# A change to a kernel

A Trainium2 kernel in raw Bass. Each change is traced through the code before it is run; then its result is given, and at the end why.

## The inputs

From the reference program:

~~~python
kernel_name = 'mk_gnn_ffn_d2_gnn_r32_83e154'
~~~

The reference program's inputs, by name, type and shape:

~~~text
x: float32 [3125, 256]
src: int32 [53125]
dst: int32 [53125]
edge_attr_32: float32 [53125, 32]
L0_gnn_Wq: float32 [256, 256]
L0_gnn_bq: float32 [256]
L0_gnn_Wk: float32 [256, 256]
L0_gnn_bk: float32 [256]
L0_gnn_Wv: float32 [256, 256]
L0_gnn_bv: float32 [256]
L0_gnn_Wo: float32 [256, 256]
L0_gnn_bo: float32 [256]
L0_ffn_Wr: float32 [256, 8]
L0_ffn_br: float32 [8]
L0_ffn_ln_g: float32 [8, 256]
L0_ffn_ln_b: float32 [8, 256]
L0_ffn_W1: float32 [8, 256, 1024]
L0_ffn_b1: float32 [8, 1024]
L0_ffn_W2: float32 [8, 1024, 256]
L0_ffn_b2: float32 [8, 256]
L1_gnn_W0: float32 [256, 256]
L1_gnn_a_src0: float32 [4, 64]
L1_gnn_a_dst0: float32 [4, 64]
L1_gnn_b0: float32 [256]
L1_gnn_W1: float32 [256, 256]
L1_gnn_a_src1: float32 [4, 64]
L1_gnn_a_dst1: float32 [4, 64]
L1_gnn_b1: float32 [256]
L1_ffn_sW1: float32 [256, 256]
L1_ffn_sb1: float32 [256]
L1_ffn_sW2: float32 [256, 128]
L1_ffn_sb2: float32 [128]
L1_ffn_sW3: float32 [128, 256]
L1_ffn_sb3: float32 [256]
L1_ffn_eW1: float32 [4, 256, 128]
L1_ffn_eb1: float32 [4, 128]
L1_ffn_eW2: float32 [4, 128, 64]
L1_ffn_eb2: float32 [4, 64]
L1_ffn_eW3: float32 [4, 64, 256]
L1_ffn_eb3: float32 [4, 256]
L1_ffn_gW: float32 [256, 4]
L1_ffn_gb: float32 [4]
~~~

## The kernel

This version passes the check below. Parts that the changes do not touch are left out, as marked.

~~~python
import concourse.bass as bass
from concourse import mybir
from contextlib import ExitStack
import numpy as np
F32, BF16, F16, I32 = mybir.dt.float32, mybir.dt.bfloat16, mybir.dt.float16, mybir.dt.int32
ALU, ACT, AX = mybir.AluOpType, mybir.ActivationFunctionType, mybir.AxisListType
P = 128
N_NODES, N_EDGES = 3125, 53125
NT = -(-N_NODES // P)
NPAD = NT * P
DUMMY = 15 * P
TABLE_ROWS = NPAD + P
# ... lines 13 to 15 left out
EX = ROWE // P
# ... lines 17 to 20 left out
SLOTS = 4
# ... lines 22 to 48 left out
    def sb(self, name, shape, dt=F32):
        return self.stack.enter_context(self.nc.sbuf_tensor(f"{self.name}_{name}", shape, dt))
    def ps(self, name, shape, dt=F32):
        return self.stack.enter_context(self.nc.psum_tensor(f"{self.name}_{name}", shape, dt))
    def sem(self, name):
        self.sems.append(self.nc.alloc_semaphore(name=f"{self.name}_{name}"))
        return self.sems[-1]
# ... lines 56 to 102 left out
        turn = [[m.ps(f"turn{i}{k}", [P, EX, P]) for k in range(3)] for i in range(2)]
# ... lines 104 to 108 left out
        edges_in, cut_done, cast_f, cast_b, valued, turned = (
            [m.sem(f"{x}{i}") for i in range(2)] for x in ("edges_in", "cut_done", "cast_f", "cast_b", "valued", "turned"))
# ... lines 111 to 170 left out
            def _(pe):
                for i in range(2):
                    for k in range(3):
                        if k < 2:
                            pe.wait_ge(cast_f[i], k + 1)
                        else:
                            pe.wait_ge(valued[i], 3)
                        for x in range(EX):
                            last = pe.transpose(turn[i][k][:, x, 0:EROWS], part_f[i][:, k, x * P:(x + 1) * P], c.ident[0:EROWS, 0:EROWS])
                        last.then_inc(turned[i], 1)
def build_neighbour_table(nc, c, g, x_in=None, x_rows=None):
    ROUNDS, PAIRS = g.rounds, g.rounds // TAIL_ROUNDS
    MIN_FULL, MAX_FULL = chunk_limits(ROUNDS)
    XC = EX * CHAINS
    with Mem(nc, f"ix{g.name}") as m:
# ... lines 186 to 300 left out
                def _(pool):
                    pool.memset(start[:, 0, :], 0.0).then_inc(started, 1)
                    pool.wait_ge(counted, 1)
                    for k in range(1, XC):
                        pool.wait_ge(started, k)
                        pool.tensor_tensor(start[:, k, :], start[:, k - 1, :], counts[:, k - 1, :], ALU.add).then_inc(started, 1)
                    pool.wait_ge(maxed, 1)
                    pool.partition_all_reduce(mdeg[:, :], sdeg[:, :], P, RMAX).then_inc(maxed, 1)
                @block.scalar
                def _(act):
                    act.wait_ge(laned, 1)
                    act.activation(fixed[:, :, 1, :], rank_f[:, 0, :].unsqueeze(1).to_broadcast([P, XC, NT]), ACT.Copy).then_inc(lanes_set, 1)
                    act.wait_ge(based, 1)
                    act.activation(fixed[:, :, 0, :], start[:, :, :], ACT.Copy).then_inc(halved, 1)
                    act.wait_ge(lanes_set, 1)
# ... lines 316 to 342 left out
        with Mem(nc, f"ixb{g.name}") as b:
# ... lines 344 to 369 left out
            with nc.Block() as block:
# ... lines 371 to 401 left out
                def _(act):
                    act.wait_ge(run_set, 2)
                    act.sem_inc(earlier_ready, 2)
                    with act.Fori(0, EU) as u:
                        for x in range(EX):
                            s = u * EX + (x + 1)
                            k = x % 2
                            act.activation(snap[:, x, :, :], of_x(run, x).rearrange("p (q t) -> p q t", t=NT), ACT.Copy).then_inc(snapped, 1)
                            act.wait_ge(same_ready, s)
                            act.activation(earlier[:, k, :, :], same[:, k, :, :], ACT.Relu, bias=c.minus1[:, 0:1]).then_inc(earlier_ready, 1)
                @block.vector
                def _(dve):
# ... lines 414 to 455 left out
                    def row(u, uk, i, first):
# ... lines 457 to 473 left out
                def _(pe):
# ... lines 475 to 498 left out
                    def row(u, uk, i, first):
# ... lines 500 to 515 left out
        with Mem(nc, f"ixc{g.name}") as d:
# ... lines 517 to 527 left out
            seq, made, valued, summed, stored = (d.sem(x) for x in ("seq", "made", "valued", "summed", "stored"))
            at_tile = lambda n, r: place[:, :, :, :, :].rearrange("p u x q r -> p (u x q) r")[:, bass.ds(n, 1), r:r + 1].rearrange("p a r -> p (a r)")
            values = g.val_c[:, :, :, :].rearrange("p u x q -> p (u x q)")
            with nc.Block() as block:
# ... lines 532 to 557 left out
                def _(pool):
                    if x_in is not None:
                        pool.wait_ge(row_known, 4)
                        for k in range(NT // GROUP):
# ... lines 562 to 567 left out
                            for t in range(GROUP * k, GROUP * (k + 1)):
                                n = P if t < NT - 1 else N_NODES - (NT - 1) * P
                                pool.indirect_dma_start(out=x_ordered[0:n, first + t % GROUP, :], out_offset=None, in_=x_in,
                                                        in_offset=bass.IndirectOffsetOnAxis(ap=row_i[0:n, t:t + 1], axis=0)).then_inc(x_loaded[k % 2], 16)
# ... lines 572 to 575 left out
                def _(act):
                    wins = act.value_load(g.counts[0:1, 2:3], min_val=1, max_val=MAX_WIN)
                    with act.Fori(0, wins) as w:
                        with act.Fori(0, ETILES // BATCH) as i:
                            for k in range(BATCH):
                                n = w * ETILES + i * BATCH + k
                                act.wait_ge(made, n * 2 + 2)
                                act.activation(oh_p[k % RING][:, :], oh_l[k % RING][:, :], ACT.Copy,
                                               scale=values[:, bass.ds(i * BATCH + k, 1)]).then_inc(valued, 1)
# ... lines 585 to 599 left out
                def _(sp):
                    sp.sem_inc(stored, 16)
                    wins = sp.value_load(g.counts[0:1, 2:3], min_val=1, max_val=MAX_WIN)
                    with sp.Fori(0, wins) as w:
                        sp.wait_ge(g.window_ready, w + 2)
                        sp.sem_inc(g.passed, 1)
                        sp.dma_start(g.neighbours[:, bass.ds(w * WIN, WIN)], table_i[:, :]).then_inc(stored, 16)
                    sp.wait_ge(stored, 16 * wins + 16)
                    sp.sem_inc(g.passed, 1)
D = 256
KC = D // P
GROUP = 5
EPS = 1e-5
def each_tile(eng, body, peel=1):
    with eng.Fori(0, (NT - peel) // 2) as i:
        for s in range(2):
            body(i * 2 + s, s)
    for t in range(NT - peel, NT):
        body(t, t % 2)
def norm_stats(nc, c, name, x, mean, inv):
    with Mem(nc, name) as m:
        stats = m.sb("stats", [P, NT, 6])
        std = m.sb("std", [P, NT])
        stat_done, aggr_done, std_done, inv_done = (m.sem(s) for s in ("stat", "aggr", "std", "inv"))
        with nc.Block() as block:
            @block.vector
            def _(dve):
                for t in range(NT):
                    dve.bn_stats(stats[:, t, :], x[:, t, :]).then_inc(stat_done, 1)
                dve.wait_ge(stat_done, NT)
                for t in range(NT):
                    dve.bn_aggr(mean[:, t, :], stats[:, t, :]).then_inc(aggr_done, 1)
                dve.wait_ge(std_done, 1)
                dve.reciprocal(inv[:, :], std[:, :]).then_inc(inv_done, 1)
                dve.wait_ge(inv_done, 1)
            @block.scalar
            def _(act):
                act.wait_ge(aggr_done, NT)
                act.activation(std[:, :], mean[:, :, 1], ACT.Sqrt, bias=c.eps[:, 0:1]).then_inc(std_done, 1)
def normalise(dve, out, x, mean, inv, t):
    if isinstance(t, int):
        return dve.tensor_scalar(out, x[:, t, :], mean[:, t, 0:1], inv[:, t:t + 1], ALU.subtract, ALU.mult)
    return dve.tensor_scalar(out, x[:, bass.ds(t, 1), :].rearrange("p a f -> p (a f)"),
                             mean[:, bass.ds(t, 1), 0:1].rearrange("p a f -> p (a f)"), inv[:, bass.ds(t, 1)],
                             ALU.subtract, ALU.mult)
def layernorm(nc, c, name, x, out):
    with Mem(nc, name) as m:
        mean, inv = m.sb("mean", [P, NT, 2]), m.sb("inv", [P, NT])
        norm_stats(nc, c, name + "s", x, mean, inv)
        normed = m.sem("normed")
        with nc.Block() as block:
            @block.vector
            def _(dve):
# ... lines 653 to 753 stand in the diff
    av = dh + 1
    v0 = D + h if qk else 0
    act_rounds = 2 if qk else 0
    dve_rounds = ROUNDS - act_rounds
    early = GROUP if qk else NT
    groups = NT // GROUP
    with Mem(nc, name) as m:
        rows = m.sb("rows", [P, SLOTS, ROUNDS, width])
        acc = m.sb("acc", [P, NT, h, av])
# ... lines 763 to 767 left out
        wv = m.sb("wv", [P, SLOTS, ROUNDS + (1 if qk else 0), h, av])
        recip = m.sb("recip", [P, 2, NT, h])
        part = m.ps("part", [P, SLOTS, 512])
        exps = None if qk else m.ps("exps", [P, SLOTS, 64])
        exps_of = lambda k: exps[:, k, 0:(ROUNDS + 1) * h].rearrange("p (r h) -> p r h", h=h)
        prod = m.sb("prod", [P, ROUNDS, D + h]) if qk else m.sb("prod", [P, ROUNDS, h])
        bias_bc = None if qk else m.sb("bias_bc", [P, D])
        idx_in = [m.sem(f"idx_in{k}") for k in range(SLOTS)]
        gathered = [m.sem(f"gathered{k}") for k in range(SLOTS)]
        (own_in, own_rest, chunk_ready, multiplied, summed, maxed, shifted, exped, weighted, act_weighted, peaked, kept, part_sum,
         rescaled, added, state_set, normed, scattered, passed, biased, gelued, bias_in, list_in, list_seen, den) = (
# ... lines 779 to 784 stand in the diff
            tail_cols = eng.value_load(g.counts[0:1, 1:2], min_val=TAIL_ROUNDS, max_val=TAIL_ROUNDS * (PAIRS - 1) * NT)
            full = eng.snap((full + (SLOTS - 1)) // SLOTS)
            return full, eng.snap(full + (tail_cols + (TAIL_ROUNDS * SLOTS - 1)) // (TAIL_ROUNDS * SLOTS))
        with nc.Block(no_gpsimd_drain=True) as block:
            @block.sync
            def _(sp):
# ... lines 791 to 810 left out
                if not qk:
                    sp.dma_start(bias_bc[:, :], bias_row.rearrange("(a n) -> a n", a=1).to_broadcast([P, D])).then_inc(bias_in, 16)
# ... lines 813 to 817 left out
                if begin is not None:
# ... lines 819 to 834 left out
            def _(pool):
                def gather_own(ts, sem):
                    for t in ts:
                        pool.indirect_dma_start(out=own[:, t, :], out_offset=None, in_=own_table,
                                                in_offset=bass.IndirectOffsetOnAxis(ap=g.order[:, t:t + 1], axis=0)).then_inc(sem, 16)
                def gather_block(i, rounds):
                    for k in range(SLOTS):
                        pool.wait_ge(idx_in[k], i * 16 + 16)
                        pool.wait_ge(weighted, i * SLOTS + (k + 1))
# ... lines 844 to 846 left out
                        for r in range(rounds):
                            pool.indirect_dma_start(out=rows[:, k, r * ROUNDS // rounds, :], out_offset=None, in_=table,
                                                    in_offset=bass.IndirectOffsetOnAxis(ap=idx[:, k, r:r + 1], axis=0)).then_inc(gathered[k], 16)
                if own_table is not None:
                    gather_own(range(early), own_in)
                gather_block(0, ROUNDS)
                if own_table is not None:
# ... lines 854 to 858 left out
                    gather_block(i, TAIL_ROUNDS)
                for t in range(NT if out_table is not None else 0):
                    if t % GROUP == 0:
                        pool.wait_ge(normed if qk else gelued, t // GROUP + 1)
                    pool.indirect_dma_start(out=out_table, out_offset=bass.IndirectOffsetOnAxis(ap=g.order[:, t:t + 1], axis=0),
# ... lines 864 to 871 stand in the diff
                if qk:
                    dve.memset(peak[:, :, :], -1.0e30).then_inc(state_set, 1)
                    dve.memset(acc[:, :, :, :], 0.0).then_inc(state_set, 1)
                    dve.wait_ge(state_set, 2)
                    dve.wait_ge(own_in, 16 * early)
                else:
                    if own_table is not None:
                        dve.wait_ge(own_in, 16 * NT)
                    dve.tensor_tensor(recip[:, 0, :, :], own[:, :, HW:HW + h], own[:, :, HW + h:HW + 2 * h], ALU.add).then_inc(state_set, 1)
                    dve.tensor_copy(acc[:, :, :, :].rearrange("p t h f -> p t (h f)"), own[:, :, 0:HW]).then_inc(state_set, 1)
# ... lines 882 to 891 stand in the diff
                def begin_scores(k, n, t, rounds):
                    at = slice(0, ROUNDS, ROUNDS // rounds)
                    row, of_row = rows[:, k, at, :], prod[:, at, :]
                    dve.wait_ge(kept, n)
                    dve.tensor_copy(score[:, k, ROUNDS:ROUNDS + 1, :], peak[:, bass.ds(t, 1), :]).then_inc(peaked, 1)
                    dve.wait_ge(chunk_ready, n)
                    if qk:
                        q = own[:, bass.ds(t, 1), :].to_broadcast([P, rounds, D + h])
                        dve.tensor_tensor(of_row, row[:, :, 0:D + h], q, ALU.mult).then_inc(multiplied, 1)
                    else:
                        dve.tensor_tensor(of_row, row[:, :, HW:HW + h], own[:, bass.ds(t, 1), HW + h:HW + 2 * h].to_broadcast([P, rounds, h]),
                                          ALU.add).then_inc(multiplied, 1)
                def sum_scores(k, n, rounds):
                    at = slice(0, ROUNDS, ROUNDS // rounds)
                    s, of_row = score[:, k, at, :], prod[:, at, :]
                    dve.wait_ge(multiplied, n)
                    if qk:
                        dve.tensor_reduce(s, of_row.rearrange("p r (h d) -> p r h d", d=av), AX.X, ALU.add).then_inc(summed, 1)
# ... lines 910 to 916 left out
                def shift_scores(k, n, t, rounds):
# ... lines 918 to 920 left out
                    dve.tensor_copy(peak[:, bass.ds(t, 1), :], new_peak[:, k, :, :]).then_inc(kept, 1)
                def weight_chunk(k, n, rounds):
                    at = slice(0, dve_rounds, ROUNDS // rounds)
                    dve.wait_ge(exped, n)
                    if not qk:
                        dve.tensor_tensor(wv[:, k, at, :, :], rows[:, k, at, 0:HW].rearrange("p r (h f) -> p r h f", f=av),
                                          exps_of(k)[:, at, :].unsqueeze(3).to_broadcast([P, wv[:, k, at, :, :].shape[1], h, av]), ALU.mult).then_inc(weighted, 1)
                        return
                    row, w = rows[:, k, at, v0:v0 + D], wv[:, k, at, :, :]
                    dve.tensor_tensor(w[:, :, :, 0:dh], row.rearrange("p r (h d) -> p r h d", d=dh),
                                      w[:, :, :, dh:dh + 1].to_broadcast([P, w.shape[1], h, dh]), ALU.mult).then_inc(weighted, 1)
                def rescale(k, n, t):
                    a = acc[:, bass.ds(t, 1), :, :].rearrange("p a h f -> p (a h) f")
                    dve.wait_ge(added, n)
                    factor = wv[:, k, ROUNDS, :, dh:dh + 1] if qk else exps_of(k)[:, ROUNDS, :].unsqueeze(2)
                    dve.tensor_tensor(a, a, factor.to_broadcast([P, h, av]), ALU.mult).then_inc(rescaled, 1)
                def accumulate(k, n, t):
                    a = acc[:, bass.ds(t, 1), :, :].rearrange("p a h f -> p (a h f)")
                    dve.wait_ge(rescaled, n)
                    dve.wait_ge(part_sum, n)
                    dve.tensor_tensor(a, a, part[:, k, 0:h * av], ALU.add).then_inc(added, 1)
# ... lines 942 to 973 left out
                    accumulate(SLOTS - 1 - back, last + (2 - back), t_back)
                dve.wait_ge(added, last + 3)
                dve.tensor_scalar(recip[:, 0, :, :], acc[:, :, :, dh], 1.0e-30, None, ALU.max).then_inc(den, 1)
                dve.wait_ge(den, 1)
                dve.reciprocal(recip[:, 1, :, :], recip[:, 0, :, :]).then_inc(den, 1)
# ... lines 979 to 984 stand in the diff
                                      recip[:, 1, part_t, :].unsqueeze(3).to_broadcast([P, GROUP, h, dh]), ALU.mult).then_inc(normed, 1)
                    if not qk:
# ... lines 987 to 992 stand in the diff
                def weigh_block(i, rounds):
                    step = ROUNDS // rounds
                    for k in range(SLOTS):
                        n = act.snap(i * SLOTS + (k + 1))
                        act.wait_ge(shifted, n)
                        act.activation(wv[:, k, 0:ROUNDS + 1:step, :, dh] if qk else exps_of(k)[:, 0:ROUNDS + 1:step, :], score[:, k, 0:ROUNDS + 1:step, :], ACT.Exp).then_inc(exped, 1)
# ... lines 999 to 1002 left out
                        elif act_rounds:
                            act.wait_ge(exped, n)
                            for r in of_act:
                                for e in range(h):
                                    last = act.activation(wv[:, k, r, e, 0:dh], rows[:, k, r, v0 + e * dh:v0 + (e + 1) * dh], ACT.Copy,
                                                          scale=wv[:, k, r, e, dh:dh + 1])
                            last.then_inc(act_weighted, 1)
                full, blocks = blocks_of(act)
                with act.Fori(0, full) as i:
# ... lines 1012 to 1022 stand in the diff
                def sum_block(i, rounds):
                    for k in range(SLOTS):
                        pe.wait_ge(weighted, i * SLOTS + (k + 1 + SLOTS))
                        if act_rounds:
                            pe.wait_ge(act_weighted, i * SLOTS + (k + 1 + SLOTS))
                        for r in range(0, ROUNDS, ROUNDS // rounds):
                            last = pe.matmul(part[:, k, 0:h * av], c.ident[:, :], wv[:, k, r, :, :].rearrange("p h f -> p (h f)"),
                                             start=(r == 0), stop=(r == ROUNDS - ROUNDS // rounds))
                        last.then_inc(part_sum, 1)
                full, blocks = blocks_of(pe)
                with pe.Fori(0, full) as i:
# ... lines 1034 to 1039 stand in the diff
    t = GROUP * k
    s = t + (1 if t >= DUMMY // P else 0)
    return slice(s, s + GROUP)
NE, HID = 8, 1024
HC = HID // P
A_ROWS = 2 * NPAD
MAX_SLOT_TILES = 57
SLOT_COLS = 60
def top_two(nc, c, name, logits, top, idx_f):
    with Mem(nc, name) as m:
        top8, idx8 = m.sb("top8", [P, NT, 8]), m.sb("idx8", [P, NT, 8], mybir.dt.uint32)
        maxed, found, copied = m.sem("maxed"), m.sem("found"), m.sem("copied")
        with nc.Block() as block:
            @block.vector
            def _(dve):
                for t in range(NT):
                    dve.max(top8[:, t, :], logits[:, t, :]).then_inc(maxed, 1)
                dve.wait_ge(maxed, NT)
                for t in range(NT):
                    dve.max_index(idx8[:, t, :], top8[:, t, :], logits[:, t, :]).then_inc(found, 1)
                dve.wait_ge(found, NT)
                dve.tensor_copy(idx_f[:, :, :], idx8[:, :, 0:2]).then_inc(copied, 1)
                dve.tensor_copy(top[:, :, :], top8[:, :, 0:2]).then_inc(copied, 1)
                dve.wait_ge(copied, 2)
def route(nc, c, r, logits):
    with Mem(nc, "rt") as m:
# ... lines 1066 to 1070 left out
        counts_ps, before_ps = m.ps("counts", [P, 512]), m.ps("before", [P, 512])
# ... lines 1072 to 1083 left out
        chain, ready, expd, summed, made, placed = (m.sem(x) for x in ("chain", "ready", "expd", "summed", "made", "placed"))
        with nc.Block() as block:
            @block.gpsimd
            def _(pool):
                pool.iota(node_f[:, :], pattern=[[P, NT]], base=0, channel_multiplier=1,
                          allow_small_or_imprecise_dtypes=True).then_inc(ready, 1)
            @block.scalar
            def _(act):
                act.wait_ge(ready, 2)
                act.activation(e2[:, :], diff[:, :], ACT.Exp).then_inc(expd, 1)
# ... lines 1094 to 1149 left out
            def _(pe):
                pe.wait_ge(ready, 3)
                flat = chosen[:, 2, :, :].rearrange("p t e -> p (t e)")
                pe.matmul(counts_ps[:, 0:NT * NE], c.ones[:, :], flat, start=True, stop=True)
                pe.matmul(before_ps[:, 0:NT * NE], c.before[:, :], flat, start=True, stop=True).then_inc(summed, 1)
                pe.matmul(slots_ps[:, :], c.zeros[:, 0:P], c.zeros[:, 0:SLOT_COLS], start=True, stop=True).then_inc(placed, 2)
                with pe.Fori(0, NT) as t:
                    for k in range(2):
                        pe.wait_ge(made, t * 4 + 2 * (k + 1))
                        pe.matmul(slots_ps[:, :], oh_lane[:, k, :], oh_tile[:, k, :], start=False, stop=True,
                                  skip_group_check=True).then_inc(placed, 1)
def experts(nc, c, r, xn_rows, y_rows, w):
    with Mem(nc, "ex") as m:
# ... lines 1163 to 1170 left out
        turn, up, down = m.ps("turn", [P, 512]), m.ps("up", [P, HC // 2, 512]), m.ps("down", [P, 2, 512])
        w_in = [m.sem(f"w_in{k}") for k in range(2)]
        (arrived, node_set, turned, scaled, up_done, act_done, down_done, y_ready, y_free, y_stored, bias_in, passed) = (
            m.sem(s) for s in ("arrived", "node_set", "turned", "scaled", "up_done", "act_done", "down_done",
                               "y_ready", "y_free", "y_stored", "bias_in", "passed"))
        def first_tile(eng, e, least=0):
            return eng.value_load(r.first_tile[0:1, bass.ds(e, 1)], min_val=least, max_val=MAX_SLOT_TILES)
        with nc.Block(no_gpsimd_drain=True) as block:
# ... lines 1179 to 1196 left out
            def _(pool):
                total = first_tile(pool, NE, NE)
                def gather(n):
# ... lines 1200 to 1203 left out
                    pool.indirect_dma_start(out=x_in[:, :], out_offset=None, in_=xn_rows,
                                            in_offset=bass.IndirectOffsetOnAxis(ap=node_at[:, :], axis=0)).then_inc(arrived, 16)
                def store(n, first=False):
                    pool.wait_ge(y_ready, n + 3)
                    if not first:
                        pool.wait_ge(y_stored, n * 16)
                    pool.sem_inc(y_free, 1)
                    pool.dma_start(y_rows[bass.ds(n, 1), :, :].rearrange("a p f -> (a p) f"),
                                   y[:, bass.ds(n % 2, 1), :].rearrange("p a f -> p (a f)")).then_inc(y_stored, 16)
# ... lines 1213 to 1243 left out
            def _(pe):
                def turn_tile(n):
                    pe.wait_ge(arrived, n * 16 + 16)
                    for h in range(KC):
                        last = pe.transpose(turn[:, h * P:(h + 1) * P], x_in[:, h * P:(h + 1) * P], c.ident[:, :])
                    last.then_inc(turned, 1)
# ... lines 1250 to 1272 left out
            def _(act):
                total = first_tile(act, NE)
                act.wait_ge(bias_in, 64)
                with act.Fori(0, total) as n:
                    e = act.value_load(r.expert[0:1, bass.ds(n, 1)], min_val=0, max_val=NE - 1)
                    for q in range(HC):
                        if q % 2 == 0:
                            act.wait_ge(up_done, n * (HC // 2) + (q // 2 + 1))
                        act.activation(hid[:, q, :], up[:, q // 2, (q % 2) * P:(q % 2 + 1) * P], ACT.Gelu, bias=b1[:, bass.ds(e, 1), q]).then_inc(act_done, 1)
def combine_and_project(nc, c, r, order, y_rows, x, w_exts, vectors, owns, h_rows):
    n, groups, h_out = len(w_exts), NT // GROUP, owns[0]
# ... lines 1284 to 1287 left out
        rows, a_t = m.sb("rows", [P, GROUP, D]), m.sb("a_t", [P, 2, KC, P])
# ... lines 1289 to 1291 left out
        turn, prod = m.ps("turn", [P, 2, 512]), m.ps("prod", [P, 2, 512])
        arrived = [m.sem(f"arrived{k}") for k in range(groups)]
        (ones_set, w_turned, w_copied, w_mult, extended, added, counted, averaged, rooted, inverted, normed, turned, copied, multiplied, taken, stored) = (
            m.sem(s) for s in ("ones_set", "w_turned", "w_copied", "w_mult", "extended", "added", "counted", "averaged", "rooted", "inverted", "normed",
                               "turned", "copied", "multiplied", "taken", "stored"))
        with nc.Block(no_gpsimd_drain=True) as block:
# ... lines 1298 to 1300 left out
                def scatter(j):
                    for t in range(GROUP * j, GROUP * (j + 1)):
                        pool.wait_ge(taken, 2 * t + 2)
                        pool.indirect_dma_start(out=h_rows, out_offset=bass.IndirectOffsetOnAxis(ap=order[:, t:t + 1], axis=0),
                                                in_=h_out[:, t, :], in_offset=None).then_inc(stored, 16)
# ... lines 1306 to 1378 left out
                def turn_tile(t):
                    pe.wait_ge(normed, t + 1)
                    if t >= 2:
                        pe.wait_ge(copied, t - 1)
                    for h in range(KC):
                        last = pe.transpose(turn[:, t % 2, h * P:(h + 1) * P], rows[:, t % GROUP, h * P:(h + 1) * P], c.ident[:, :])
                    last.then_inc(turned, 1)
                def multiply(t):
                    pe.wait_ge(copied, t + 1)
                    if t >= 2:
                        pe.wait_ge(taken, 2 * t - 2)
                    for h in range(KC):
                        last = pe.matmul(prod[:, t % 2, 0:GW], a_t[:, t % 2, h, :], w_exts[0][:, h, :], start=(h == 0), stop=(h == KC - 1))
                    last.then_inc(multiplied, 1)
# ... lines 1393 to 1399 left out
GH, GC = 4, 64
HW = GH * (GC + 1)
TW = HW + 2 * GH
GW = D + 2 * GH
QH = 8
QW = D + QH
KVW = QW + D
E2, SH2, EH1, EH2 = 4, 128, 128, 64
def finish(nc, c, x, own, gw, gb, w, out, out_row):
    groups, TURNS = NT // GROUP, ((0, 1), (2, 3), (4,))
    UP, DOWN = KC + E2, 1 + E2 // 2
    of = lambda k: slice(GROUP * k, GROUP * (k + 1))
    with Mem(nc, "f") as m:
# ... lines 1413 to 1421 left out
        rows = m.sb("rows", [P, GROUP, D])
# ... lines 1423 to 1433 left out
        turn = m.ps("turn", [P, 512])
# ... lines 1435 to 1443 left out
        with nc.Block(no_gpsimd_drain=True) as block:
# ... lines 1445 to 1556 left out
            def _(act):
# ... lines 1558 to 1576 left out
                for t in range(NT):
                    k, j, s = t // GROUP, t % GROUP, t % 2
                    ahead = k + 1 < groups
                    for q in range(UP):
                        if q % 2 == 0:
                            act.wait_ge(up1, t * (UP // 2) + (q // 2 + 1))
                        act.activation(h1[:, s, q, :], p1[:, q // 2, (q % 2) * P:(q % 2 + 1) * P], ACT.Relu,
                                       bias=bias1[:, q:q + 1]).then_inc(act1, 1)
# ... lines 1585 to 1704 left out
def program(nc, a, out):
    Mem.past.clear()
    dram = lambda name, shape, dt=F32: nc.dram_tensor(name, shape, dt, kind="Internal").ap()
    with Mem(nc, "all") as m:
        c = Names()
        c.lane_f, c.iota_f = m.sb("lane_f", [P, 1]), m.sb("iota_f", [P, WIN])
        c.ident, c.before, c.ones = (m.sb(x, [P, P]) for x in ("ident", "before", "ones"))
# ... lines 1712 to 1728 left out
        h_rows = [dram(f"h_rows{i}", (TABLE_ROWS, TW)) for i in range(2)]
# ... lines 1730 to 1733 left out
        with Mem(nc, "edges") as e:
# ... lines 1735 to 1738 left out
            with Mem(nc, "qkv") as q:
                x_all = q.sb("x_all", [P, NT, D])
                qkv_w, qkv_b = q.sb("w", [P, KC, 3 * D]), q.sb("bias", [P, 3 * D])
                x_loaded, w_ready = [q.sem(f"x_loaded{k}") for k in range(NT // GROUP)], q.sem("w_ready")
                part_b, key_stored = [q.sb(f"part_b{i}", [EROWS, 3, ROWE], BF16) for i in range(2)], q.sem("key_stored")
# ... lines 1744 to 1751 left out
            for g, other in zip(graphs, graphs[::-1]):
                g.val_c = other.value_of
                build_neighbour_table(nc, c, g, *((a.x, x_rows) if g is graphs[1] else ()))
# ... lines 1755 to 1758 left out
        ga = [m.sb(f"ga{i}", [P, KC, GW]) for i in range(2)]
        vectors = [m.sb(f"vectors{i}", [P, KC, 2 * GH]) for i in range(2)]
        with Mem(nc, "first") as first:
            wo, bo = first.sb("wo", [P, KC, D]), first.sb("bo", [P, D])
            row_f = first.sb("row_f", [P, 2, NT])
            weights_in = first.sem("weights_in")
# ... lines 1765 to 1767 left out
            for i, (v, s_src, s_dst) in enumerate(((a.gW0, a.a_src0, a.a_dst0), (a.gW1, a.a_src1, a.a_dst1))):
                loads.append((ga[i][:, :, 0:D], by_half(v)))
                for k, s in enumerate((s_src, s_dst)):
                    for h in range(GH):
                        late.append((vectors[i][(h % 2) * GC:(h % 2 + 1) * GC, h // 2, k * GH + h:k * GH + h + 1],
                                     s[h, :].rearrange("(c o) -> c o", o=1)))
            with Mem(nc, "at") as p:
                own = p.sb("own", [P, NT, QW])
                attend(nc, c, graphs[0], "att", QH, own, q_rows, kv_rows, KVW, att_rows, True, begin=(loads, late, vectors, weights_in))
            xn_rows = dram("xn_rows", (NPAD, D))
            add_and_norm(nc, c, att_rows, graphs[1].order, row_f, out_row, wo, bo, wr, br, weights_in, 16 * (len(loads) + len(late)), x, logits, xn_rows)
# ... lines 1779 to 1781 left out
        route(nc, c, r, logits)
        w = Names()
        w.w1, w.w2, w.b1, w.b2, w.ln_g, w.ln_b = a.W1, a.W2, a.b1, a.b2, a.ln_g, a.ln_b
        experts(nc, c, r, xn_rows, y_rows, w)
        g = graphs[1]
# ... lines 1787 to 1800 stand in the diff
    groups = NT // GROUP
    of = lambda k: slice(GROUP * k, GROUP * (k + 1))
    hd, half = D // QH, 3 * D // 2
    q_scale = float(hd ** -0.5)
    with Mem(nc, "qk") as m:
# ... lines 1806 to 1808 left out
        rows, a_t = m.sb("rows", [P, 2 * GROUP, D]), m.sb("a_t", [P, 2, KC, P])
        turn, prod = m.ps("turn", [P, 2, 512]), m.ps("prod", [P, 2, 2, 512])
        fill = {}
        for _, width, low in fills:
            if (width, str(low)) not in fill:
                fill[width, str(low)] = m.sb(f"fill{len(fill)}", [P, width]), low
        n_low = sum(low is not None for _, low in fill.values())
        (cleared, lowered, filled, counted, averaged, rooted, inverted, normed, turned, copied, multiplied, taken, stored) = (
            m.sem(s) for s in ("cleared", "lowered", "filled", "counted", "averaged", "rooted", "inverted", "normed", "turned", "copied",
                               "multiplied", "taken", "stored"))
        def heads(rows):
            return rows.rearrange("p t (h d) -> p t h d", d=hd + 1)
        def by_head(cols):
            return cols.rearrange("p (h d) -> p h d", d=hd)
        with nc.Block() as block:
            @block.sync
            def _(sp):
                sp.wait_ge(lowered, n_low)
                for table, width, low in fills:
                    sp.dma_start(table, fill[width, str(low)][0][:, :]).then_inc(filled, 16)
                for k in range(groups):
                    sp.wait_ge(taken, GROUP * (k + 1))
                    sp.dma_start(tiles(q_rows, QW)[:, table_tiles(k), :], q_all[:, of(k), :]).then_inc(stored, 16)
                    sp.dma_start(tiles(kv_rows, KVW)[:, table_tiles(k), :], kv_all[:, of(k), :]).then_inc(stored, 16)
                sp.wait_ge(filled, 16 * len(fills))
                sp.wait_ge(key_stored, 32)
                sp.wait_ge(stored, 32 * groups)
            @block.vector
            def _(dve):
# ... lines 1838 to 1845 left out
                def norm_tile(t):
                    dve.wait_ge(inverted, t // GROUP + 1)
                    if t >= 2 * GROUP:
                        dve.wait_ge(turned, t - 2 * GROUP + 1)
# ... lines 1850 to 1910 left out
            def _(pe):
                def turn_tile(t):
                    pe.wait_ge(normed, t + 1)
                    if t >= 2:
                        pe.wait_ge(copied, t - 1)
                    for h in range(KC):
                        last = pe.transpose(turn[:, t % 2, h * P:(h + 1) * P], rows[:, t % (2 * GROUP), h * P:(h + 1) * P], c.ident[:, :])
                    last.then_inc(turned, 1)
# ... lines 1919 to 1932 left out
def add_and_norm(nc, c, att_rows, order, row_f, out_row, wo, bo, wr, br, weights_in, all_weights, x, logits, xn_rows):
    groups = NT // GROUP
# ... lines 1935 to 1937 left out
    with Mem(nc, "an") as m:
        att, xt, xn = (m.sb(s, [P, NT, D]) for s in ("att", "xt", "xn"))
        a_t = m.sb("a_t", [P, 2, KC, P])
# ... lines 1941 to 1943 left out
        turn = m.ps("turn", [P, 2, 512])
        prod = m.ps("prod", [P, GROUP, 512])
        scores = m.ps("scores", [P, 512])
        loaded = [m.sem(f"loaded{k}") for k in range(groups)]
        row_known, biased, turned, copied, used, added, scored, stored = (
            m.sem(s) for s in ("row_known", "biased", "turned", "copied", "used", "added", "scored", "stored"))
        counted, averaged, rooted, inverted, normed = ([m.sem(f"{s}{i}") for i in range(2)] for s in ("counted", "averaged", "rooted", "inverted", "normed"))
        with nc.Block(no_gpsimd_drain=True) as block:
            @block.sync
            def _(sp):
                for k in range(groups):
                    sp.wait_ge(normed[1], GROUP * (k + 1))
                    sp.dma_start(xn_rows[GROUP * k * P:GROUP * (k + 1) * P, :].rearrange("(t p) f -> p t f", p=P), xn[:, of(k), :]).then_inc(stored, 16)
                sp.wait_ge(stored, 16 * groups)
            @block.gpsimd
            def _(pool):
                for t in range(NT):
                    pool.indirect_dma_start(out=att[:, t, :], out_offset=None, in_=att_rows,
                                            in_offset=bass.IndirectOffsetOnAxis(ap=order[:, t:t + 1], axis=0)).then_inc(loaded[t // GROUP], 16)
            @block.tensor
            def _(pe):
                def turn_tile(rows, n):
                    if n >= 2:
                        pe.wait_ge(copied, n - 1)
                    for h in range(KC):
                        last = pe.transpose(turn[:, n % 2, h * P:(h + 1) * P], rows[:, h * P:(h + 1) * P], c.ident[:, :])
                    last.then_inc(turned, 1)
# ... lines 1971 to 2108 left out
~~~

## The check

Each version is built for the chip and then run in the instruction-level simulator with its race detector on. The run must end, and the outputs must be finite and agree with the reference within bounds. A version can fail by a data race, a semaphore race, a deadlock, NaN or inf, wrong values, a read of memory that it has not written, or a refusal by the build. The simulator fills memory that was never written with NaN and refuses most reads of bytes that still belong to an earlier tile.

## Change 1, to the kernel above

~~~diff
--- before.py
+++ after.py
@@ -653,101 +653,7 @@
                 for t in range(NT):
                     normalise(dve, out[:, t, :], x, mean, inv, t).then_inc(normed, 1)
                 dve.wait_ge(normed, NT)
-def project(nc, c, name, weights, bias, n_out, banks, a=None, norm=None, take_dve=None, store=None, n_stores=0, load=None,
-            scatter=None):
-    with Mem(nc, name) as m:
-        rows = m.sb("rows", [P, 2, D])
-        a_t = m.sb("a_t", [P, 2, KC, P])
-        turn = m.ps("turn", [P, 2, 512])
-        prod = m.ps("prod", [P, 2, banks, 512])
-        per = n_out // banks
-        loaded = [m.sem(f"loaded{k}") for k in range(NT // GROUP)]
-        tiles_in, staged, turned, copied, multiplied, taken, stored = (
-            m.sem(s) for s in ("tiles_in", "staged", "turned", "copied", "mult", "taken", "stored"))
-        scattered = m.sem("scattered")
-        def stage(eng, t, s):
-            eng.wait_ge(turned, t + 1)
-            if norm is not None:
-                normalise(eng, rows[:, s, :], *norm, t).then_inc(staged, 1)
-                return
-            if load is not None:
-                eng.wait_ge(tiles_in, t + 1)
-            eng.activation(rows[:, s, :], a[:, bass.ds(t, 1), :].rearrange("p a f -> p (a f)"), ACT.Copy).then_inc(staged, 1)
-        with nc.Block(no_gpsimd_drain=True) as block:
-            @block.sync
-            def _(sp):
-                if load is not None:
-                    for k in range(NT // GROUP):
-                        load(sp, k).then_inc(loaded[k], 16)
-                    for k in range(NT // GROUP):
-                        sp.wait_ge(loaded[k], 16)
-                        sp.sem_inc(tiles_in, GROUP)
-                if store is not None:
-                    for k in range(NT // GROUP):
-                        sp.wait_ge(taken, GROUP * (k + 1) + 2)
-                        for ins in store(sp, k):
-                            ins.then_inc(stored, 16)
-                    sp.wait_ge(stored, 16 * (NT // GROUP) * n_stores)
-            @block.gpsimd
-            def _(pool):
-                if scatter is not None:
-                    for t in range(NT):
-                        pool.wait_ge(taken, t + 3)
-                        scatter(pool, t).then_inc(scattered, 16)
-                    pool.wait_ge(scattered, 16 * NT)
-            @block.tensor
-            def _(pe):
-                pe.sem_inc(multiplied, 2)
-                pe.sem_inc(turned, 2)
-                def turn_tile(t, s):
-                    pe.wait_ge(staged, t + 1)
-                    pe.wait_ge(copied, t + 1)
-                    for h in range(KC):
-                        last = pe.transpose(turn[:, s, h * P:(h + 1) * P], rows[:, s, h * P:(h + 1) * P], c.ident[:, :])
-                    last.then_inc(turned, 1)
-                def multiply(t, s):
-                    pe.wait_ge(copied, t + 3)
-                    pe.wait_ge(taken, t + 1)
-                    for b in range(banks):
-                        out = prod[:, s, b, 0:per]
-                        for h in range(KC):
-                            last = pe.matmul(out, a_t[:, s, h, :], weights[:, h, b * per:(b + 1) * per],
-                                             start=(h == 0), stop=(bias is None and h == KC - 1))
-                        if bias is not None:
-                            last = pe.matmul(out, c.ones[0:1, :], bias[0:1, b * per:(b + 1) * per], start=False, stop=True)
-                    last.then_inc(multiplied, 1)
-                def tile(t, s):
-                    if not (isinstance(t, int) and t == NT - 1):
-                        turn_tile(t + 1, 1 - s)
-                    multiply(t, s)
-                turn_tile(0, 0)
-                each_tile(pe, tile)
-            @block.scalar
-            def _(act):
-                act.sem_inc(copied, 2)
-                def tile(t, s):
-                    act.wait_ge(turned, t + 3)
-                    act.wait_ge(multiplied, t + 1)
-                    act.activation(a_t[:, s, :, :].rearrange("p h n -> p (h n)"), turn[:, s, 0:D], ACT.Copy).then_inc(copied, 1)
-                    if norm is None and not (isinstance(t, int) and t + 2 >= NT):
-                        stage(act, t + 2, s)
-                if norm is None:
-                    for t in range(2):
-                        stage(act, t, t)
-                each_tile(act, tile, peel=3)
-            @block.vector
-            def _(dve):
-                dve.sem_inc(taken, 2)
-                def tile(t, s):
-                    if norm is not None and not (isinstance(t, int) and t + 2 >= NT):
-                        stage(dve, t + 2, s)
-                    dve.wait_ge(multiplied, t + 3)
-                    take_dve(dve, t, prod[:, s, :, :]).then_inc(taken, 1)
-                if norm is not None:
-                    for t in range(2):
-                        stage(dve, t, t)
-                each_tile(dve, tile, peel=3)
-def attend(nc, c, g, name, heads, own, own_table, table, width, out_table, qk, bias_row=None, begin=None):
+def attend(nc, c, g, name, heads, own, own_table, table, width, out_table, qk, bias_row=None, begin=None, onward=None):
     ROUNDS, PAIRS = g.rounds, g.rounds // TAIL_ROUNDS
     MIN_FULL, MAX_FULL = chunk_limits(ROUNDS)
     h, dh = heads, D // heads
@@ -779,6 +685,10 @@
             m.sem(s) for s in ("own_in", "own_rest", "chunk_ready", "multiplied", "summed", "maxed", "shifted",
                                "exped", "weighted", "act_weighted", "peaked", "kept", "part_sum", "rescaled", "added", "state_set",
                                "normed", "scattered", "passed", "biased", "gelued", "bias_in", "list_in", "list_seen", "den"))
+        if onward is not None:
+            next_w, next_own, next_rows = onward
+            a_t = m.sb("a_t", [P, 2, KC, P])
+            turned, copied, projected, taken, sent = (m.sem(s) for s in ("turned", "copied", "projected", "taken", "sent"))
         vectors_cleared = m.sem("vectors_cleared") if begin is not None else None
         def blocks_of(eng):
             full = eng.value_load(g.counts[0:1, 0:1], min_val=MIN_FULL, max_val=MAX_FULL)
@@ -864,8 +774,18 @@
                                             in_=own[:, t, 0:D], in_offset=None).then_inc(scattered, 16)
                 if out_table is not None:
                     pool.wait_ge(scattered, 16 * NT)
+                if onward is not None:
+                    for t in range(NT):
+                        pool.wait_ge(taken, t + 1)
+                        pool.indirect_dma_start(out=next_rows, out_offset=bass.IndirectOffsetOnAxis(ap=g.order[:, t:t + 1], axis=0),
+                                                in_=next_own[:, t, :], in_offset=None).then_inc(sent, 16)
+                    pool.wait_ge(sent, 16 * NT)
             @block.vector
             def _(dve):
+                dve.sem_inc(weighted, SLOTS)
+                dve.sem_inc(added, 3)
+                dve.sem_inc(rescaled, 2)
+                dve.sem_inc(kept, 1)
                 if begin is not None:
                     for buf in begin[2]:
                         dve.memset(buf[:, :, :], 0.0).then_inc(vectors_cleared, 1)
@@ -882,10 +802,6 @@
                     dve.wait_ge(state_set, 2)
                     dve.scalar_tensor_tensor(peak[:, :, :], recip[:, 0, :, :], 0.2, recip[:, 0, :, :], ALU.mult, ALU.max).then_inc(state_set, 1)
                     dve.wait_ge(state_set, 3)
-                dve.sem_inc(weighted, SLOTS)
-                dve.sem_inc(added, 3)
-                dve.sem_inc(rescaled, 2)
-                dve.sem_inc(kept, 1)
                 full, blocks = blocks_of(dve)
                 def tile_at(at):
                     return dve.value_load(listed[0:1, bass.ds(at, 1), 0], min_val=0, max_val=NT - 1)
@@ -979,6 +895,12 @@
                 dve.wait_ge(den, 2)
                 if not qk:
                     dve.wait_ge(bias_in, 16)
+                def take_group(k):
+                    for t in range(GROUP * k, GROUP * (k + 1)):
+                        prod_t = part[:, 2 + t % 2, 0:GW]
+                        dve.wait_ge(projected, t + 1)
+                        dve.tensor_copy(next_own[:, t, 0:HW].rearrange("p (h f) -> p h f", f=av)[:, :, 0:dh], prod_t[:, 0:D].rearrange("p (h f) -> p h f", f=dh))
+                        dve.tensor_copy(next_own[:, t, HW:TW], prod_t[:, D:GW]).then_inc(taken, 1)
                 for k in range(groups):
                     part_t = slice(GROUP * k, GROUP * (k + 1))
                     dve.tensor_tensor(own[:, part_t, 0:D].rearrange("p t (h d) -> p t h d", d=dh), acc[:, part_t, :, 0:dh],
@@ -987,6 +909,10 @@
                         dve.wait_ge(normed, k + 1)
                         dve.tensor_tensor(own[:, part_t, 0:D], own[:, part_t, 0:D], bias_bc[:, :].unsqueeze(1).to_broadcast([P, GROUP, D]),
                                           ALU.add).then_inc(biased, 1)
+                    if onward is not None and k > 0:
+                        take_group(k - 1)
+                if onward is not None:
+                    take_group(groups - 1)
             @block.scalar
             def _(act):
                 act.sem_inc(act_weighted, SLOTS)
@@ -1012,11 +938,21 @@
                     weigh_block(i, ROUNDS)
                 with act.Fori(full, blocks) as i:
                     weigh_block(i, TAIL_ROUNDS)
+                def copy_group(k):
+                    for t in range(GROUP * k, GROUP * (k + 1)):
+                        act.wait_ge(turned, t + 1)
+                        if t >= 2:
+                            act.wait_ge(projected, t - 1)
+                        act.activation(a_t[:, t % 2, :, :].rearrange("p h n -> p (h n)"), part[:, t % 2, 0:D], ACT.Copy).then_inc(copied, 1)
                 if not qk:
                     for k in range(groups):
                         act.wait_ge(biased, k + 1)
                         out = own[:, GROUP * k:GROUP * (k + 1), 0:D]
                         act.activation(out, out, ACT.Gelu).then_inc(gelued, 1)
+                        if onward is not None and k > 0:
+                            copy_group(k - 1)
+                    if onward is not None:
+                        copy_group(groups - 1)
             @block.tensor
             def _(pe):
                 pe.sem_inc(part_sum, 2)
@@ -1034,6 +970,26 @@
                     sum_block(i, ROUNDS)
                 with pe.Fori(full, blocks) as i:
                     sum_block(i, TAIL_ROUNDS)
+                def turn_tile(t):
+                    pe.wait_ge(gelued, t // GROUP + 1)
+                    if t >= 2:
+                        pe.wait_ge(copied, t - 1)
+                    for f in range(KC):
+                        last = pe.transpose(part[:, t % 2, f * P:(f + 1) * P], own[:, t, f * P:(f + 1) * P], c.ident[:, :])
+                    last.then_inc(turned, 1)
+                def multiply(t):
+                    pe.wait_ge(copied, t + 1)
+                    if t >= 2:
+                        pe.wait_ge(taken, t - 1)
+                    for f in range(KC):
+                        last = pe.matmul(part[:, 2 + t % 2, 0:GW], a_t[:, t % 2, f, :], next_w[:, f, :], start=(f == 0), stop=(f == KC - 1))
+                    last.then_inc(projected, 1)
+                if onward is not None:
+                    turn_tile(0)
+                    for t in range(NT):
+                        if t + 1 < NT:
+                            turn_tile(t + 1)
+                        multiply(t)
 def tiles(table, w):
     return table.rearrange("(t p) w -> p t w", p=P)
 def table_tiles(k):
@@ -1787,14 +1743,7 @@
         with Mem(nc, "gat") as p:
             own = [p.sb(f"own{i}", [P, NT, TW]) for i in range(2)]
             combine_and_project(nc, c, r, g.order, y_rows.rearrange("t p f -> (t p) f"), x, ga, vectors, own, h_rows[0])
-            attend(nc, c, g, "gt0", GH, own[0], None, h_rows[0], TW, None, False, bias_row=a.gb0)
-            def take_dve(dve, t, prod):
-                row = own[1][:, bass.ds(t, 1), :].rearrange("p a f -> p (a f)")
-                dve.tensor_copy(row[:, 0:HW].rearrange("p (h f) -> p h f", f=GC + 1)[:, :, 0:GC], prod[:, 0, 0:D].rearrange("p (h f) -> p h f", f=GC))
-                return dve.tensor_copy(row[:, HW:TW], prod[:, 0, D:GW])
-            project(nc, c, "gap1", ga[1], None, GW, 1, a=own[0][:, :, 0:D], take_dve=take_dve,
-                    scatter=lambda pool, t: pool.indirect_dma_start(
-                        out=h_rows[1], out_offset=bass.IndirectOffsetOnAxis(ap=g.order[:, t:t + 1], axis=0), in_=own[1][:, t, :], in_offset=None))
+            attend(nc, c, g, "gt0", GH, own[0], None, h_rows[0], TW, None, False, bias_row=a.gb0, onward=(ga[1], own[1], h_rows[1]))
             attend(nc, c, g, "gt1", GH, own[1], None, h_rows[1], TW, None, False, bias_row=a.gb1)
             finish(nc, c, x, own[1], gw, gb, a, out, out_row)
 def project_qkv(nc, c, wt, bias, w_ready, x, x_loaded, key_stored, q_rows, kv_rows, fills):
~~~

### Trace

1. The diff, in order:
- `project` is deleted with its `rows`, `a_t`, `turn`, `prod`, `tiles_in` and `staged`. `attend` gains `onward=None`.
- `attend` under `onward` gets SBUF `a_t` [P, 2, KC, P] and semaphores `turned`, `copied`, `projected`, `taken`, `sent`.
- Pool gets a scatter loop from `next_own` to `next_rows`.
- Four `dve.sem_inc` lines move to the top of the vector block.
- Vector gets `take_group` (reads PSUM banks 2 and 3 of `part`).
- Scalar gets `copy_group` (reads banks 0 and 1, writes `a_t`).
- Tensor gets `turn_tile` and `multiply` (write banks 0/1 and 2/3).
- `program` passes `onward=(ga[1], own[1], h_rows[1])` to gt0 and drops the `project` call.

2. Moved increments. `weighted` += 4 now happens before the state is set. Pool waits `weighted >= i * SLOTS + (k + 1)`, which for i=0 is 1 to 4, so the first gathers may start before `peak` and `acc` are initialised. Do those gathers touch anything the setup uses? They write `rows[:, k, ...]`; the setup touches `peak`, `acc`, `recip` and `own`, which are separate tensors. PE waits `weighted >= k + 1 + SLOTS`, 5 at the least, which needs a real `weight_chunk`. No consumer of computed data is released.

3. The other three: `added` 3, `rescaled` 2, `kept` 1. The printed waits on them are `begin_scores`, `rescale`, `accumulate` and the tail, all on Vector after `dve.wait_ge(state_set, 2)` or 3 in program order. A Vector instruction cannot pass those sequencer waits, so the early credit exposes no unset `peak` or `acc`. The users in left-out lines cannot be checked here.

4. Does the early gather wait on something that now arrives late? For qk, Pool issues `gather_own(range(early), own_in)`, then the block. Vector later waits `own_in >= 16 * early`, which Pool has already issued. The move only removes a dependence, so no cycle comes from it.

5. Bank takeover. `part` is [P, SLOTS, 512] fp32: 2 KiB per slot, one bank each. `turn_tile(0)` writes bank 0, last read by Vector's `accumulate`. Can it start early? It waits `gelued >= 1`; that Gelu waits `biased >= 1`; that add follows `dve.wait_ge(added, last + 3)`, the final accumulation. The same chain covers `multiply(0)` and `multiply(1)` in banks 2 and 3, which carry no `taken` wait. Earlier `matmul`s there are on PE itself, which the Trainium skill's TensorE page says complete in program order.

6. Banks 0/1 in steady state. `turn_tile(t)` for t>=2 waits `copied >= t - 1`, meaning copies 0 to t-2 are done. t=2 needs copied 1, so tile 0 has left bank 0. At t=12, copied 11 covers tile 10. At t=24, copied 23 covers tile 22. The copy of t waits `turned >= t + 1`. While it reads bank t%2, PE may write only bank (t+1)%2 for transposes; turn t+2 needs copied t+1. No conflict remains.

7. Banks 2/3. `multiply(t)` waits `taken >= t - 1`, so takes 0 to t-2 are done; t=2 needs 1, t=24 needs 23. Vector reads bank 2 + t%2 after `projected >= t + 1`. The first of its two `tensor_copy` instructions has no increment; does `taken` cover it? The Trainium skill's VectorE page states the next op does not start until the pipe empties; the two copies have no read-after-write between them. The second one's completion therefore follows the first.

8. `a_t`. Scalar writes slot t%2 after `projected >= t - 1`, multiplies 0 to t-2 done, so tile t-2 no longer reads it. PE reads after `copied >= t + 1`. Slot contents: 256 columns, `p (h n)` with h=2, n=128, matching the transposes at f*P.

9. Cycle hunt, the likeliest trouble as groups are interleaved on three engines. PE order: turn 0, turn 1, mult 0, turn 2, ..., turn 5, mult 4.
- turn 5 needs `gelued` 2. Scalar at k=1 does Gelu before `copy_group(0)`, needing `biased` 2. Vector at k=1 issues that add before `take_group(0)`.
- `copy_group(0)` copies 0 to 4 need turned 1 to 5 and projected up to 3: multiplies 0 to 2. multiply 2 needs taken 1, provided by `take_group(0)`, already running.
- take 4 needs projected 5, multiply 4, which follows turn 5 (gelued 2, already given) and copied 5.
- multiply 5 needs copied 6 from `copy_group(1)`, after Gelu 2, after `biased` 3, which Vector reaches once `take_group(0)` ends at projected 5. No need points forward.

10. Last trips. turn 20 needs gelued 5; Scalar at k=4 issues that Gelu before `copy_group(3)`, and Vector issues `biased` 5 before `take_group(3)`. Then `copy_group(4)` and `take_group(4)` drain tiles 20 to 24; t=24 skips `turn_tile(25)`. Final values: turned, copied, projected, taken all 25. It ends.

11. `own` reads. `turn_tile(t)` reads `own[:, t, 0:256]` after that group's Gelu; Vector and Scalar then write only other groups. The `own` here is `own[0]`, distinct from `next_own`, `own[1]`.

12. Shapes. h=4, dh=64, av=65, HW=260, TW=268, GW=264. The first copy is [P,4,64] from `prod_t[:, 0:256]`; the second writes columns 260:268 from 256:264, 8 each. GW fits one bank. Transposes are SBUF to PSUM in fp32 with `c.ident` 128x128. `activation` PSUM to SBUF and `tensor_copy` PSUM to SBUF are legal.

13. Who writes column 64 of each head in `own[1]`? The removed `take_dve` did not either; `combine_and_project` receives both `owns` and has `ones_set`, its body being left out. gt0's added code skips these columns, so whatever it set is kept. `ga[1]` arrives through the same `w_exts` and nothing in gt0 alters it.

14. Scatter. Pool waits `taken >= t + 1`, sends [P, 268] to `h_rows[1]`, and finally waits `sent >= 400`. All increments are 16 from one queue and only the full total is awaited. gt1 reads `h_rows[1]` and overwrites `own[1]` only after that. The old `scattered` wait has its counterpart.

15. Names and space. `turned`, `copied` and the rest are made only with `onward`, and every use of them sits under an `onward` test or in a helper called only there. `a_t` adds 2 KiB in gt0 only; the total cannot be formed from printed lines. No printed caller of `project` remains.

16. No fault was found. The riskiest access is PE reusing `part` banks that Vector accumulated from, closed by `dve.wait_ge(added, last + 3)` through `biased` and `gelued` to `pe.wait_ge(gelued, t // GROUP + 1)`. The interleaved groups should neither stall nor collide. A pass is forecast, with the remaining doubt in unseen lines and space.

Verdict before the run: it passes the check (chance of passing: 88 in 100).

### Result

The version passed the check. It also gave the right result on a Trainium2 chip.

## Why change 1 passed

A near version read memory that it had not written, or went out of bounds:

~~~text
RuntimeError: Attempt to read data for psum tensor gt0_part (id: 37) accessed memory that's potentially conflicting with
  - att_part (line 52, 
~~~

From that version to this one:

~~~diff
--- before.py
+++ after.py
@@ -689,5 +689,5 @@
             next_w, next_own, next_rows = onward
             a_t = m.sb("a_t", [P, 2, KC, P])
-            turned, copied, multiplied, taken, sent = (m.sem(s) for s in ("turned", "copied", "mult", "taken", "sent"))
+            turned, copied, projected, taken, sent = (m.sem(s) for s in ("turned", "copied", "projected", "taken", "sent"))
         vectors_cleared = m.sem("vectors_cleared") if begin is not None else None
         def blocks_of(eng):
@@ -899,5 +899,5 @@
                     for t in range(GROUP * k, GROUP * (k + 1)):
                         prod_t = part[:, 2 + t % 2, 0:GW]
-                        dve.wait_ge(multiplied, t + 1)
+                        dve.wait_ge(projected, t + 1)
                         dve.tensor_copy(next_own[:, t, 0:HW].rearrange("p (h f) -> p h f", f=av)[:, :, 0:dh], prod_t[:, 0:D].rearrange("p (h f) -> p h f", f=dh))
                         dve.tensor_copy(next_own[:, t, HW:TW], prod_t[:, D:GW]).then_inc(taken, 1)
@@ -943,5 +943,5 @@
                         act.wait_ge(turned, t + 1)
                         if t >= 2:
-                            act.wait_ge(multiplied, t - 1)
+                            act.wait_ge(projected, t - 1)
                         act.activation(a_t[:, t % 2, :, :].rearrange("p h n -> p (h n)"), part[:, t % 2, 0:D], ACT.Copy).then_inc(copied, 1)
                 if not qk:
@@ -984,5 +984,5 @@
                     for f in range(KC):
                         last = pe.matmul(part[:, 2 + t % 2, 0:GW], a_t[:, t % 2, f, :], next_w[:, f, :], start=(f == 0), stop=(f == KC - 1))
-                    last.then_inc(multiplied, 1)
+                    last.then_inc(projected, 1)
                 if onward is not None:
                     turn_tile(0)
~~~

The easiest place to break is the semaphore between PE and Vector in `take_group`. `attend` already has a `multiplied`, raised in `begin_scores` by `.then_inc(multiplied, 1)` and awaited in `sum_scores`.

The near version bound `multiplied` again under `onward`. By the code, the score products in gt0 then raised the same semaphore as PE's `multiply`, so `dve.wait_ge(multiplied, t + 1)` could be met before any projection.

Vector then reads `part[:, 2 + t % 2, 0:GW]` too early. In gt0 `sum_block` writes columns 0 to 259 (4 × 65), while GW is 264. The second copy, `prod_t[:, D:GW]`, reads 256 to 263, so columns 260 to 263 are unwritten in gt0. The "att" call wrote 8 × 33 = 264 columns of its own `part`, which fits the message naming `gt0_part` and `att_part`. The message does not name the instruction; this copy is the likely one.

Here `projected` is a fresh name, raised only by `last.then_inc(projected, 1)`, so `dve.wait_ge(projected, t + 1)` means that tile's matmul has written all 264 columns. The bank reuse is ordered by `dve.wait_ge(added, last + 3)`, then `biased`, `gelued` and `pe.wait_ge(gelued, t // GROUP + 1)`. The deciding rule comes from the code.

The trace in hindsight. The forecast was right. Steps 5 to 10 decided it: the bank handover and the absence of a cycle recount correctly, for example `turn_tile(20)` needs `gelued` 5.

Step 7 claims more than its source gives in "The second one's completion therefore follows the first": the VectorE page calls the DRAIN "not a data-visibility fence" and says a next op that is not held starts earlier, so the cited text does not give that order.

Step 15 checked where the new names are used, not whether one rebinds an older semaphore; it missed the near version's risk.

Steps 3 and 13 left matters to left-out lines, and step 15 left the space total open; the passing check settles these for this build.

To carry over. When a removed helper's stages are folded into a larger function, check each new semaphore name against the names that function's closures already use, and check that the awaited count comes only from the new producer.
